# A change to a kernel

A Trainium2 kernel in Tile for eight cores. Each change is traced through the code before it is run; then its result is given, and at the end why.

## The inputs

From the reference program:

~~~python
kernel_name = 'mk_prb_d1_jaxref_r4_b4ee80'
~~~

The reference program's inputs, by name, type and shape, before any split over the cores:

~~~text
L0_attn_x: bfloat16 [2, 2048, 256]
L0_attn_Wq: bfloat16 [256, 256]
L0_attn_Wk: bfloat16 [256, 256]
L0_attn_Wv: bfloat16 [256, 256]
L0_attn_Wo: bfloat16 [256, 256]
L0_attn_bo: bfloat16 [256]
L0_ffn_router_w: bfloat16 [8, 256]
L0_ffn_expert_w1: bfloat16 [8, 1024, 256]
L0_ffn_expert_w2: bfloat16 [8, 256, 1024]
~~~

## The kernel

This version passes the check below.

~~~python
import numpy as np
import ml_dtypes
import concourse.bass as bass
from concourse import mybir
from concourse.libnrt import PhysicalAddress, get_dma_mask_from_physical, logical_to_physical_core_id
BF = mybir.dt.bfloat16
F32 = mybir.dt.float32
U32 = mybir.dt.uint32
AF = mybir.ActivationFunctionType
OP = mybir.AluOpType
AX = mybir.AxisListType
ET = mybir.EngineType
NEG = -1e30
G8 = [list(range(8))]
def input_shard_spec():
    return {}
def pick(mask, used, n):
    out = 0
    for b in range(16):
        if (mask >> b) & 1 and not (used >> b) & 1:
            out |= 1 << b
            n -= 1
            if n == 0:
                return out
    raise AssertionError("not enough DMA engines")
def peers(arm):
    base = arm.logical - arm.logical % 8
    ph = [logical_to_physical_core_id(base + r, arm.node_id_4, trn_type="TRN2") for r in range(8)]
    masks = [get_dma_mask_from_physical(arm.pa.phys, p) for p in ph]
    return arm.logical % 8, [PhysicalAddress.from_phys(p) for p in ph], masks
def plan(masks, ranks, n):
    used, res = 0, {}
    for r in sorted(ranks, key=lambda r: bin(masks[r]).count("1")):
        res[r] = pick(masks[r], used, n)
        used |= res[r]
    return res
def const_bf():
    p = np.arange(128)
    c = {}
    c["ident"] = np.eye(128)
    c["tri"] = (p[:, None] < p[None, :]) * 1.0
    c["ones"] = np.ones((128, 128))
    c["ngti"] = (p[:, None] >= p[None, :]) * -1.0
    c["Pd"] = np.eye(128) - 1 / 256
    c["Po"] = np.full((128, 128), -1 / 256)
    cmN = np.where(p[None, :] > p[:, None], NEG, 0.0)
    c["cmN"] = cmN
    c["bdm"] = (p[:, None] // 16 == p[None, :] // 16) * 1.0
    lm = np.zeros((128, 4, 9))
    for t in range(4):
        for u in range(9):
            lm[:, t, u] = (2 * t + p // 64 < u)
    c["Lm"] = lm.reshape(128, 36)
    c["iotaA"] = np.tile(np.arange(1, 193), (128, 1))
    c["iotaB"] = np.tile(np.concatenate([np.arange(1, 129), np.arange(192, 128, -1)]), (128, 1))
    c["iotaM"] = np.tile(np.concatenate([np.arange(129, 193), np.arange(1, 129)]), (128, 1))
    off, o = {}, 0
    for k, v in c.items():
        off[k] = (o, o + v.shape[1])
        o += v.shape[1]
    return np.concatenate(list(c.values()), 1).astype(ml_dtypes.bfloat16), off
def const_pid():
    p = np.arange(128)
    t = np.zeros((8, 128, 24), np.float32)
    for r in range(8):
        t[r, :, 0] = 192 - p % 64 if r % 2 else 129 + p % 64
        t[r, :, 1] = NEG if r % 4 == 0 else 0.0
        t[r, :, 2 + 4 + (r ^ 1) % 4] = 1.0
        t[r, :, 10:14] = np.arange(4)[None] < r % 4
        t[r, :, 14] = p + 1
        t[r, :, 15:23] = np.arange(8)[None]
    return t
def kernel(tc, ins, outs):
    nc = tc.nc
    V, S, PE, GP, SY = nc.vector, nc.scalar, nc.tensor, nc.gpsimd, nc.sync
    out = outs[0].ap().flatten_outer_dims()
    x = ins["L0_attn_x"].ap().flatten_outer_dims().rearrange("(n p) d -> p n d", p=128)
    cb, off = const_bf()
    cb_d = nc.inline_tensor(cb)
    cp_d = nc.inline_tensor(const_pid())
    import contextlib
    with contextlib.ExitStack() as es:
        sb = es.enter_context(tc.tile_pool(name="sb", bufs=1))
        ps = es.enter_context(tc.tile_pool(name="ps", bufs=2, space=bass.MemoryType.PSUM))
        dr = es.enter_context(tc.tile_pool(name="dr", bufs=1, space=bass.MemoryType.DRAM))
        rm = sb.tile([128, 8, 16], F32, name="rm")
        wsd = sb.tile([128, 8, 4], BF, name="wsd")
        ma = sb.tile([128, 4, 34], F32, name="ma")
        ymO = sb.tile([128, 4, 256], BF, name="ymO")
        ymS = sb.tile([128, 4, 256], BF, name="ymS")
        ydO = sb.tile([128, 2, 256], BF, name="ydO")
        ydS = sb.tile([128, 2, 256], BF, name="ydS")
        full = sb.tile([128, 8, 4, 256], BF, name="full")
        NS = 20
        cc = es.enter_context(tc.collective(replica_groups=G8, shared_outs=[rm[:], wsd[:], ma[:], ymO[:], ymS[:], ydO[:], ydS[:], full[:]], sems=NS))
        def H():
            return ps.tile([128, 2, 512], F32, name="h", tag="h", bufs=2)
        def Gb(dt=F32, tag="g"):
            return ps.tile([128, 512 if dt == F32 else 1024], dt, name="g" if dt == F32 else "gb", tag=tag, bufs=2)
        sched = es.enter_context(tc.manual_schedule())
        pid = SY.partition_id()
        gpid = GP.partition_id()
        C = sb.tile([128, cb.shape[1]], BF, name="C")
        ce = off["Po"][1]
        S.dma_start(out=C[:, 0:ce], in_=cb_d[:, 0:ce])
        xo = sb.tile([128, 5, 256], BF, name="xo")
        SY.dma_start(out=xo[:, 1:5], in_=x[:, bass.ds(pid * 4, 4), :])
        rn = sb.tile([8, 256], BF, name="rn")
        SY.dma_start(out=rn[:], in_=ins["L0_ffn_router_w"][:, :])
        SY.dma_start(out=xo[:, 0:1], in_=x[:, bass.ds((pid * 4 + 31) % 32, 1), :])
        cp = sb.tile([128, 24], F32, name="cp")
        SY.dma_start(out=cp[:], in_=cp_d[bass.ds(pid, 1)].rearrange("o p f -> p (o f)"))
        def c(k):
            a, b = off[k]
            return C[:, a:b]
        ident = c("ident")
        bdm = c("bdm")
        wr = sb.tile([128, 2, 3, 256], BF, name="wr")
        for i, k in enumerate(("Wq", "Wk", "Wv")):
            S.dma_start(out=wr[:, :, i, :], in_=ins["L0_attn_" + k].ap().rearrange("(k p) c -> p k c", p=128))
        S.preload_act_table_set("natural_log_exp_and_others")
        w1n = sb.tile([128, 8, 256], BF, name="w1n")
        SY.dma_start(out=w1n[:], in_=ins["L0_ffn_expert_w1"][bass.ds(pid, 1)].rearrange("o (c p) d -> p (o c) d", p=128))
        SY.dma_start(out=C[:, ce:], in_=cb_d[:, ce:])
        dofs = (pid // 4) * 16
        xf = sb.tile([128, 32, 256], BF, name="xf")
        def load_xf(i):
            d_ = dofs if i < 2 else (gpid // 4) * 16
            o = (16 - d_ if i < 2 else d_) + (i % 2) * 8
            (SY if i < 2 else GP).dma_start(out=xf[:, i * 8:(i + 1) * 8], in_=x[:, bass.ds(o, 8), :])
        load_xf(0)
        load_xf(1)
        w2n = sb.tile([128, 2, 1024], BF, name="w2n")
        def late_loads():
            GP.dma_start(out=w2n[:], in_=w2d)
            load_xf(2)
            load_xf(3)
        w2d = ins["L0_ffn_expert_w2"][bass.ds(gpid, 1)].rearrange("o (c p) f -> p (o c) f", p=128)
        Wo = ins["L0_attn_Wo"].ap()
        woA = sb.tile([128, 256], BF, name="woA")
        woL = sb.tile([128, 256], BF, name="woL")
        SY.dma_start(out=woA[:], in_=Wo[64:192, :])
        SY.dma_start(out=woL[0:64], in_=Wo[0:64, :])
        SY.dma_start(out=woL[64:128], in_=Wo[192:256, :])
        bo = sb.tile([128, 256], BF, name="bo")
        SY.dma_start(out=bo[:], in_=ins["L0_attn_bo"].ap().partition_broadcast(128))
        xb = sb.tile([128, 4, 256], F32, name="xb")
        zt = sb.tile([128, 512], BF, name="zt")
        V.memset(zt[:], 0.0)
        hw = H()
        def warm(tile, n, w=512):
            for i in range(n):
                PE.matmul(tile[:, i % 2, 0:w], lhsT=zt[:, 0:128], rhs=zt[:, 0:w], start=True, stop=True, skip_group_check=True)
        warm(hw, 11)
        qkp = sb.tile([128, 5, 2, 4, 32], BF, name="qkp")
        GP.memset(qkp[:], 0.0)
        GP.memset(qkp[:, :, 1, :, 16:17], 1.0)
        va = sb.tile([128, 5, 4, 17], BF, name="va")
        GP.memset(va[:, :, :, 16:17], 1.0)
        m2 = sb.tile([128, 34], F32, name="m2")
        GP.memset(m2[:], 0.0)
        kcs = sb.tile([128, 2, 9], F32, name="kcs")
        GP.memset(kcs[:], 0.0)
        tmB = sb.tile([64, 9, 128], BF, name="tmB")
        GP.memset(tmB[:], 0.0)
        st6 = sb.tile([128, 5, 6], F32, name="st6")
        mv = sb.tile([128, 5, 2], F32, name="mv")
        xT = sb.tile([128, 2, 5, 128], BF, name="xT")
        rT = sb.tile([128, 2, 8], BF, name="rT")
        lnv = sb.tile([128, 5], F32, name="lnv")
        rstd = sb.tile([128, 5], F32, name="rstd")
        std = sb.tile([128, 5], F32, name="std")
        ngm = sb.tile([128, 5], F32, name="ngm")
        Wc = sb.tile([128, 2, 768], BF, name="Wc")
        px = Gb(BF)
        for k in range(2):
            for t in range(4):
                PE.transpose(px[:, k * 512 + t * 128:k * 512 + (t + 1) * 128], xo[:, 1 + t, k * 128:(k + 1) * 128], ident)
        prt = Gb(BF)
        for k in range(2):
            PE.transpose(prt[:, k * 8:(k + 1) * 8], rn[:, k * 128:(k + 1) * 128], ident[0:8, 0:8])
        for k in range(2):
            PE.transpose(prt[:, 512 + k * 128:512 + (k + 1) * 128], xo[:, 0, k * 128:(k + 1) * 128], ident)
        S.copy(xT[:, 0, 1:5].rearrange("p t q -> p (t q)"), px[:, 0:512])
        S.copy(xT[:, 1, 1:5].rearrange("p t q -> p (t q)"), px[:, 512:1024])
        for t in (1, 2, 3, 4):
            V.bn_stats(st6[:, t], xo[:, t])
        V.tensor_copy(rT[:].rearrange("p k e -> p (k e)"), prt[:, 0:16])
        for t in (1, 2, 3, 4):
            V.bn_aggr(mv[:, t], st6[:, t])
        V.tensor_scalar(lnv[:, 1:5], mv[:, 1:5, 1], 1e-5, None, op0=OP.add)
        S.activation(lnv[:, 1:5], lnv[:, 1:5], AF.Ln)
        S.activation(rstd[:, 1:5], lnv[:, 1:5], AF.Exp, scale=-0.5)
        S.activation(std[:, 1:5], lnv[:, 1:5], AF.Exp, scale=0.5)
        S.copy(xT[:, :, 0], prt[:, 512:768].rearrange("p (k q) -> p k q", k=2))
        V.tensor_scalar(ngm[:, 1:5], mv[:, 1:5, 0], -1.0, None, op0=OP.mult)
        psc = Gb(tag="d")
        for k in range(2):
            PE.matmul(psc[:, 64:72], lhsT=c("ones"), rhs=rT[:, k], start=k == 0, stop=k == 1, skip_group_check=True)
        for t in range(4):
            for k in range(2):
                PE.matmul(psc[:, t * 8:(t + 1) * 8], lhsT=xT[:, k, 1 + t], rhs=rT[:, k], start=k == 0, stop=k == 1, skip_group_check=True)
        def wcen(m):
            hp = H()
            for k in range(2):
                P = c("Pd") if k == m else c("Po")
                PE.matmul(hp[:, 0, 0:384].rearrange("p (a b) -> p a b", a=2), lhsT=P, rhs=wr[:, k, 0:2, 64:256], start=k == 0, stop=k == 1)
            for k in range(2):
                P = c("Pd") if k == m else c("Po")
                PE.matmul(hp[:, 1, 0:192], lhsT=P, rhs=wr[:, k, 2, 64:256], start=k == 0, stop=k == 1, skip_group_check=True)
            for k in range(2):
                P = c("Pd") if k == m else c("Po")
                PE.matmul(hp[:, 1, 192:384].rearrange("p (a b) -> p a b", a=3), lhsT=P, rhs=wr[:, k, :, 0:64], start=k == 0, stop=k == 1, skip_group_check=True)
            S.copy(Wc[:, m].rearrange("p (b c) -> p b c", b=2), hp[:, :, 0:384])
        wcen(0)
        wcen(1)
        w1T = sb.tile([128, 2, 1024], BF, name="w1T")
        w1R = sb.tile([128, 2, 1024], BF, name="w1R")
        pws = []
        for k in range(2):
            pw = Gb(BF)
            for f in range(8):
                PE.transpose(pw[:, f * 128:(f + 1) * 128], w1n[:, f, k * 128:(k + 1) * 128], ident)
            pws.append(pw)
        rs8 = sb.tile([128, 8], F32, name="rs8")
        V.tensor_copy(rs8[:], psc[:, 64:72])
        sc = sb.tile([128, 4, 8], F32, name="sc")
        mx = sb.tile([128, 4, 8], F32, name="mx")
        mi = sb.tile([128, 4, 8], U32, name="mi")
        for t in range(4):
            V.scalar_tensor_tensor(sc[:, t], rs8[:], ngm[:, 1 + t:2 + t], psc[:, t * 8:(t + 1) * 8], op0=OP.mult, op1=OP.add)
        for t in range(4):
            V.max(mx[:, t], sc[:, t])
        for t in range(4):
            V.max_index(mi[:, t], mx[:, t], sc[:, t])
        dz = sb.tile([128, 4], F32, name="dz")
        w12 = sb.tile([128, 2, 4], F32, name="w12")
        mif = sb.tile([128, 4, 2], F32, name="mif")
        oh = sb.tile([128, 2, 4, 8], F32, name="oh")
        sel = sb.tile([128, 4, 8], BF, name="sel")
        msg = sb.tile([128, 8, 16], F32, name="msg")
        msw = sb.tile([128, 8, 4], BF, name="msw")
        we = sb.tile([128, 4, 8], F32, name="we")
        we2 = sb.tile([128, 4, 8], F32, name="we2")
        V.tensor_tensor(dz[:], mx[:, :, 1], mx[:, :, 0], op=OP.subtract)
        V.tensor_copy(mif[:], mi[:, :, 0:2])
        V.tensor_tensor(dz[:], dz[:], rstd[:, 1:5], op=OP.mult)
        S.activation(dz[:], dz[:], AF.Exp)
        for k in range(2):
            S.copy(w1R[:, k], pws[k][:])
        i8 = cp[:, 15:23].unsqueeze(1).to_broadcast([128, 4, 8])
        for j in range(2):
            V.tensor_tensor(oh[:, j], i8, mif[:, :, j:j + 1].to_broadcast([128, 4, 8]), op=OP.is_equal)
        V.tensor_tensor(sel[:], oh[:, 0], oh[:, 1], op=OP.add)
        pp = Gb(tag="d")
        sl = lambda a, b: sel[:, a:b].rearrange("p t e -> p (t e)")
        onesm = c("ones")
        PE.matmul(pp[:, 0:40].rearrange("p (b e) -> p b e", b=5), lhsT=onesm, rhs=sel[:, 0:1].to_broadcast([128, 5, 8]), start=True, stop=False, skip_group_check=True)
        PE.matmul(pp[:, 0:8], lhsT=c("ngti"), rhs=sel[:, 0], start=False, stop=False, skip_group_check=True)
        PE.matmul(pp[:, 8:32], lhsT=c("tri"), rhs=sl(1, 4), start=False, stop=False, skip_group_check=True)
        for j in range(1, 4):
            PE.matmul(pp[:, 8 * (j + 1):40].rearrange("p (b e) -> p b e", e=8), lhsT=onesm, rhs=sel[:, j:j + 1].to_broadcast([128, 4 - j, 8]), start=False, stop=j == 3, skip_group_check=True)
        V.tensor_copy(msg[:, :, 4:8], rstd[:, 1:5].unsqueeze(1).to_broadcast([128, 8, 4]))
        V.scalar_tensor_tensor(msg[:, :, 0:4].rearrange("p e t -> p t e"), pp[:, 0:32].rearrange("p (t e) -> p t e", t=4), 1.0, sel[:], op0=OP.add, op1=OP.mult)
        V.tensor_copy(msg[:, :, 8:16], pp[:, 32:40].unsqueeze(1).to_broadcast([128, 8, 8]))
        V.bn_stats(st6[:, 0], xo[:, 0])
        V.bn_aggr(mv[:, 0], st6[:, 0])
        V.tensor_scalar(lnv[:, 0:1], mv[:, 0, 1:2], 1e-5, None, op0=OP.add)
        S.activation(lnv[:, 0:1], lnv[:, 0:1], AF.Ln)
        S.activation(rstd[:, 0:1], lnv[:, 0:1], AF.Exp, scale=-0.5)
        S.preload_act_table_set("gelu_and_others")
        V.tensor_scalar(w12[:, 0], dz[:], 1.0, None, op0=OP.add)
        V.reciprocal(w12[:, 0], w12[:, 0])
        V.tensor_tensor(w12[:, 1], dz[:], w12[:, 0], op=OP.mult)
        V.tensor_tensor(we[:], oh[:, 0], w12[:, 0].unsqueeze(2).to_broadcast([128, 4, 8]), op=OP.mult)
        V.tensor_tensor(we2[:], oh[:, 1], w12[:, 1].unsqueeze(2).to_broadcast([128, 4, 8]), op=OP.mult)
        V.tensor_tensor(we[:], we[:], we2[:], op=OP.add)
        V.tensor_tensor(msw[:].rearrange("p e t -> p t e"), we[:], std[:, 1:5].unsqueeze(2).to_broadcast([128, 4, 8]), op=OP.mult)
        pad = sb.tile([128, 128], BF, name="pad")
        GP.tensor_copy(pad[:], cp[:, 1:2].to_broadcast([128, 128]))
        def route(src, dst, sem):
            for arm in tc.SwitchCoreId([ET.Pool], n=128):
                me, pa, masks = peers(arm)
                mk = plan(masks, range(8), 2)
                cc.remote_dma_fused([
                    bass.RemoteDMATransfer(dma_engine_mask=mk[r], srcs=[src[:, r]], dsts=[
                        bass.Dst(dst[:, me % 4 + (4 if r // 4 == me // 4 else 0)], rid=pa[r].rid, pnc=pa[r].pnc, write_sem=cc.sems[sem].sem)])
                    for r in range(8)])
            cc.wait_inc(cc.sems[sem], 16, acquire=[dst[:]])
        SEM_O, SEM_S, SEM_D, SEM_W, SEM_F = 2, 3, 4, 5, 6
        route(msg, rm, 0)
        route(msw, wsd, SEM_W)
        late_loads()
        qT = sb.tile([128, 4, 128], BF, name="qT")
        qT2 = sb.tile([128, 4, 128], BF, name="qT2")
        kT = sb.tile([128, 5, 128], BF, name="kT")
        hl = H()
        for t in range(4):
            for k in range(2):
                PE.matmul(hl[:, t // 2, (t % 2) * 192:(t % 2 + 1) * 192], lhsT=xT[:, k, 1 + t], rhs=Wc[:, k, 576:768], start=k == 0, stop=k == 1, skip_group_check=True)
        phl = Gb()
        for k in range(2):
            PE.matmul(phl[:, 0:128], lhsT=xT[:, k, 0], rhs=Wc[:, k, 640:768], start=k == 0, stop=k == 1)
        for t in range(4):
            o = hl[:, t // 2, (t % 2) * 192:(t % 2 + 1) * 192]
            S.activation(qkp[:, 1 + t, :, :, 0:16], o[:, 0:128].rearrange("p (a h e) -> p a h e", a=2, h=4), AF.Copy, scale=rstd[:, 1 + t:2 + t])
        V.tensor_scalar(qkp[:, 0, 1, :, 0:16], phl[:, 0:64].rearrange("p (h e) -> p h e", h=4), rstd[:, 0:1], None, op0=OP.mult)
        V.tensor_scalar(va[:, 0, :, 0:16], phl[:, 64:128].rearrange("p (h e) -> p h e", h=4), rstd[:, 0:1], None, op0=OP.mult)
        qs = sb.tile([128, 4, 192], F32, name="qs")
        qmx = sb.tile([128, 4, 12], F32, name="qmx")
        qe = sb.tile([128, 4, 192], BF, name="qe")
        kE = sb.tile([128, 4, 192], BF, name="kE")
        kw = sb.tile([128, 4, 192], F32, name="kw")
        kR = sb.tile([128, 4, 192], BF, name="kR")
        vg = sb.tile([128, 4, 192], BF, name="vg")
        kp = sb.tile([128, 4, 192], BF, name="kp")
        def gproj(col):
            hq = [Gb(tag="d"), Gb(tag="d")]
            for t in range(4):
                for k in range(2):
                    PE.matmul(hq[t // 2][:, (t % 2) * 192:(t % 2 + 1) * 192], lhsT=xT[:, k, 1 + t], rhs=Wc[:, k, col:col + 192], start=k == 0, stop=k == 1, skip_group_check=True)
            return hq, [hq[t // 2][:, (t % 2) * 192:(t % 2 + 1) * 192] for t in range(4)]
        def nat(w, hh):
            for j in range(2):
                hd = Gb(tag="d")
                h = hh * 2 + j
                for u in range(2):
                    t = w * 2 + u
                    PE.matmul(hd[:, u * 256:(u + 1) * 256], lhsT=qT[h * 32:h * 32 + 16, t], rhs=kT[h * 32:h * 32 + 16, t:t + 2].rearrange("p t q -> p (t q)"), start=u == 0, stop=False, skip_group_check=True)
                PE.matmul(hd[:].rearrange("p (u b k) -> p u b k", u=2, b=2)[:, :, 1], lhsT=ident, rhs=c("cmN").unsqueeze(1).to_broadcast([128, 2, 128]), start=False, stop=w == 1, skip_group_check=True)
                if w == 0:
                    PE.matmul(hd[:, 0:128], lhsT=ident, rhs=pad[:], start=False, stop=True, skip_group_check=True)
                V.tensor_reduce(qkp[:, 1 + w * 2:3 + w * 2, 0, h, 16], hd[:].rearrange("p (u c) -> p u c", u=2), axis=AX.X, op=OP.max, negate=True)
        w2T = sb.tile([128, 8, 256], BF, name="w2T")
        def w1p(m):
            hp = H()
            for j in range(2):
                for k in range(2):
                    PE.matmul(hp[:, j], lhsT=c("Pd") if k == m else c("Po"), rhs=w1R[:, k, j * 512:(j + 1) * 512], start=k == 0, stop=k == 1)
            S.copy(w1T[:, m], hp[:].rearrange("p j c -> p (j c)"))
        def w2t(f2):
            pw = Gb(BF)
            for f in range(4):
                for k in range(2):
                    PE.transpose(pw[:, f * 256 + k * 128:f * 256 + (k + 1) * 128], w2n[:, k, (f2 * 4 + f) * 128:(f2 * 4 + f + 1) * 128], ident)
            (V.tensor_copy if f2 else S.copy)(w2T[:, f2 * 4:f2 * 4 + 4].rearrange("p f d -> p (f d)"), pw[:])
        xgs, wss = {}, {}
        COLS = ((0, 128, 256), (64, 192, 0))
        SS = {}
        PW = {}
        def sbuild(pair):
            a = pair % 2
            for i in (1 - a, a):
                s = pair * 2 + i
                Sx = sb.tile([128, 4, 192], BF, name="Sx", tag="Sx", bufs=8)
                SS[pair, i] = Sx
                for t in (2, 3, 0, 1):
                    V.tensor_scalar(Sx[:, t], c("iotaB") if i else c("iotaM") if a else c("iotaA"), rm[:, s, t:t + 1], rm[:, s, 4 + t:5 + t], op0=OP.is_equal, op1=OP.mult)
        def disp(pair, mid=None):
            a = pair % 2
            cols = COLS[a]
            mo, md, whole = ((0, 64)[a], 0), ((128, 0)[a], 128), 1 - a
            xg = sb.tile([128, 2, 320], BF, name="xg", tag="xg", bufs=4)
            if pair == 0:
                pg = [Gb(), Gb()]
            else:
                hp = H()
                pg = [hp[:, 0], hp[:, 1]]
            for i in (whole, 1 - whole):
                if i != whole and mid is not None:
                    mid()
                for t in (2, 3, 0, 1):
                    for k in range(2):
                        s = pair * 2 + i
                        lt = xf[:, s * 4 + t, k * 128:(k + 1) * 128]
                        st = i == whole and t == 2
                        sp = i != whole and t == 1
                        Sx = SS[pair, i]
                        if i == whole and t >= 2:
                            oc = min(cols[i], cols[2])
                            PE.matmul(pg[k][:, oc:oc + 192], lhsT=lt, rhs=Sx[:, t, :], start=st, stop=False, skip_group_check=True)
                            continue
                        PE.matmul(pg[k][:, cols[i]:cols[i] + 128], lhsT=lt, rhs=Sx[:, t, mo[i]:mo[i] + 128], start=False, stop=sp, skip_group_check=True)
                        if t >= 2:
                            PE.matmul(pg[k][:, cols[2]:cols[2] + 64], lhsT=lt, rhs=Sx[:, t, md[i]:md[i] + 64], start=False, stop=False, skip_group_check=True)
            if pair == 0:
                V.tensor_copy(xg[:, 0], pg[0][:, 0:320])
                V.tensor_copy(xg[:, 1], pg[1][:, 0:320])
            else:
                S.copy(xg[:], hp[:, :, 0:320])
            xgs[pair] = xg
        def slotw(half):
            pws = Gb()
            for a in range(2):
                pair = half * 2 + a
                mo, md = ((0, 64)[a], 0), ((128, 0)[a], 128)
                for i in range(2):
                    for t in range(4):
                        PE.matmul(pws[:, a * 2 + i:a * 2 + i + 1], lhsT=SS[pair, i][:, t, mo[i]:mo[i] + 128], rhs=wsd[:, pair * 2 + i, t:t + 1], start=t == 0, stop=t == 3, skip_group_check=True)
                for i in range(2):
                    for t in (2, 3):
                        PE.matmul(pws[a * 64:(a + 1) * 64, 4:5], lhsT=SS[pair, i][:, t, md[i]:md[i] + 64], rhs=wsd[:, pair * 2 + i, t:t + 1], start=i == 0 and t == 2, stop=i == 1 and t == 3, skip_group_check=True)
            ws = sb.tile([128, 5], F32, name="ws", tag="ws", bufs=2)
            V.tensor_copy(ws[:], pws[:, 0:5])
            wss[half] = ws
        PTs = {}
        def sct(w, hh, hd=None, n=0):
            hd = hd or H()
            warm(hd, n)
            for u in range(2):
                for b in range(2):
                    for j in range(2):
                        h = hh * 2 + j
                        t = w * 2 + u
                        o = (u * 2 + b) * 128
                        PE.matmul(hd[:, j, o:o + 128], lhsT=kT[h * 32:h * 32 + 17, t + b], rhs=qT2[h * 32:h * 32 + 17, t], start=u == 0 and b == 0, stop=w == 1, skip_group_check=True)
            if w == 0:
                for j in range(2):
                    PE.matmul(hd[:, j, 0:128], lhsT=ident, rhs=pad[:], start=False, stop=True, skip_group_check=True)
            PT = sb.tile([128, 2, 512], BF, name="PT", tag="PT", bufs=4)
            S.activation(PT[:], hd[:], AF.Exp, scale=0.25)
            for j in range(2):
                own = PT[:, j].rearrange("p (u b q) -> p u b q", u=2, b=2)[:, :, 1]
                GP.affine_select(out=own, in_=own, pattern=[[0, 2], [1, 128]], compare_op=OP.is_ge, fill=0.0, base=0, channel_multiplier=-1)
            PTs[w, hh] = PT
        hTs, ysbs = {}, {}
        def ffn1(pair, mids={}):
            half, a = pair // 2, pair % 2
            if a == 0:
                hTs[half] = sb.tile([128, 8, 640], BF, name="hT", tag="hT", bufs=2)
                ysbs[half] = sb.tile([128, 5, 256], BF, name="ysb", tag="ysb", bufs=2)
            hT, xg = hTs[half], xgs[pair]
            for f2 in range(4):
                hp = H()
                for j in range(2):
                    f = f2 * 2 + j
                    for k in range(2):
                        PE.matmul(hp[:, j, 0:320], lhsT=w1T[:, k, f * 128:(f + 1) * 128], rhs=xg[:, k], start=k == 0, stop=k == 1)
                S.activation(hT[:, f2 * 2:f2 * 2 + 2, a * 320:(a + 1) * 320], hp[:, :, 0:320], AF.Gelu)
                if f2 in mids:
                    mids[f2]()
        MT = {0: 0, 1: 128, 4: 256, 2: 384, 3: 512}
        def ffn2(half, m):
            hT, ysb, mt = hTs[half], ysbs[half], MT[m]
            py = Gb(tag="d")
            for f in range(8):
                PE.matmul(py[:, 0:256], lhsT=hT[:, f, mt:mt + 128], rhs=w2T[:, f], start=f == 0, stop=f == 7)
            if m % 2:
                S.activation(ysb[:, m], py[:, 0:256], AF.Copy, scale=wss[half][:, m:m + 1])
            else:
                V.tensor_scalar(ysb[:, m], py[:, 0:256], wss[half][:, m:m + 1], None, op0=OP.mult)
        def send(half, which):
            ysb = ysbs[half]
            for arm in tc.SwitchCoreId([ET.Pool], n=128):
                me, pa, masks = peers(arm)
                die = me // 4 if half else 1 - me // 4
                ym, yd = (ymS, ydS) if half else (ymO, ydO)
                sem = cc.sems[(SEM_D if which == 2 else SEM_S) if half else SEM_O].sem
                if which < 2:
                    grp = [die * 4 + which * 2 + i for i in range(2)]
                    mk = plan(masks, grp, 4)
                    cc.remote_dma_fused([
                        bass.RemoteDMATransfer(dma_engine_mask=mk[r], srcs=[ysb[:, r % 4]], dsts=[
                            bass.Dst(ym[:, me % 4], rid=pa[r].rid, pnc=pa[r].pnc, write_sem=sem)]) for r in grp])
                else:
                    grp = [die * 4 + i for i in range(4)]
                    mk = plan(masks, grp, 2)
                    cc.remote_dma_fused([
                        bass.RemoteDMATransfer(dma_engine_mask=mk[r], srcs=[ysb[(r % 4 // 2) * 64:(r % 4 // 2 + 1) * 64, 4]], dsts=[
                            bass.Dst(yd[(me % 2) * 64:(me % 2 + 1) * 64, me % 4 // 2], rid=pa[r].rid, pnc=pa[r].pnc, write_sem=sem)]) for r in grp])
        al = sb.tile([128, 4, 64], BF, name="al")
        LB = sb.tile([128, 512], BF, name="LB")
        AT = sb.tile([128, 512], BF, name="AT")
        avr = sb.tile([128, 2, 2, 4], F32, name="avr")
        def av(w):
            pav = Gb()
            pv4 = pav[:, 0:136].rearrange("p (u h e) -> p u h e", u=2, h=4)
            for hh in range(2):
                for u in range(2):
                    for j in range(2):
                        for b in range(2):
                            o = (u * 2 + b) * 128
                            PE.matmul(pv4[:, u, hh * 2 + j], lhsT=PTs[w, hh][:, j, o:o + 128], rhs=va[:, w * 2 + u + b, hh * 2 + j], start=b == 0, stop=b == 1, skip_group_check=True)
            V.reciprocal(avr[:, w], pv4[:, :, :, 16])
            V.tensor_tensor(al[:, w * 2:w * 2 + 2].rearrange("p u (h e) -> p u h e", h=4), pv4[:, :, :, 0:16], avr[:, w].unsqueeze(3).to_broadcast([128, 2, 4, 16]), op=OP.mult)
        tmA = sb.tile([128, 8, 128], BF, name="tmA")
        ma_w = sb.tile([128, 4, 34], F32, name="mw")
        pre = sb.tile([128, 34], F32, name="pre")
        preA = sb.tile([128, 128], BF, name="preA")
        Lm = c("Lm").rearrange("p (t u) -> p t u", t=4)
        def gtot():
            hA = H()
            for b, n in ((0, 128), (1, 64)):
                for t in range(4):
                    PE.matmul(hA[:, b, t * 128:(t + 1) * 128], lhsT=kp[0:n, t, 0:128], rhs=vg[0:n, t, 0:128], start=True, stop=True, skip_group_check=True)
            gB = Gb()
            for b, n in ((0, 128), (1, 64)):
                for t in range(4):
                    PE.matmul(gB[0:64, (b * 4 + t) * 64:(b * 4 + t + 1) * 64], lhsT=kp[0:n, t, 128:192], rhs=vg[0:n, t, 128:192], start=True, stop=True, skip_group_check=True)
            gk = Gb()
            for t in range(4):
                PE.matmul(gk[:, 0:9], lhsT=kp[:, t, 0:128], rhs=Lm[:, t], start=t == 0, stop=t == 3, skip_group_check=True)
            for t in range(4):
                PE.matmul(gk[0:64, 16:25], lhsT=kp[:, t, 128:192], rhs=Lm[:, t], start=t == 0, stop=t == 3, skip_group_check=True)
            V.tensor_tensor(tmA[:], hA[:].rearrange("p b (t c) -> p (b t) c", t=4), bdm.unsqueeze(1).to_broadcast([128, 8, 128]), op=OP.mult)
            V.tensor_tensor(tmB[:, 0:8, 64:128], gB[0:64].rearrange("p (t c) -> p t c", t=8), bdm[0:64, 0:64].unsqueeze(1).to_broadcast([64, 8, 64]), op=OP.mult)
            V.tensor_copy(kcs[:, 0], gk[:, 0:9])
            V.tensor_copy(kcs[0:64, 1], gk[0:64, 16:25])
            V.tensor_reduce(m2[:, 0:16], tmA[:, 0:4].rearrange("p t (h e) -> p e t h", e=16), axis=AX.XY, op=OP.add)
            V.tensor_reduce(m2[0:64, 17:33], tmB[:, 0:4, 64:128].rearrange("p t (h e) -> p e t h", e=16), axis=AX.XY, op=OP.add)
            V.tensor_copy(m2[:, 16:17], kcs[:, 0, 8:9])
            V.tensor_copy(m2[:, 33:34], kcs[:, 1, 8:9])
            for arm in tc.SwitchCoreId([ET.Pool], n=128):
                me, pa, masks = peers(arm)
                grp = range(me // 4 * 4, me // 4 * 4 + 4)
                mk = plan(masks, grp, 4)
                cc.remote_dma_fused([
                    bass.RemoteDMATransfer(dma_engine_mask=mk[r], srcs=[m2[:]], dsts=[
                        bass.Dst(ma[:, me % 4], rid=pa[r].rid, pnc=pa[r].pnc, write_sem=cc.sems[1].sem)])
                    for r in grp])
            cc.wait_inc(cc.sems[1], 16, acquire=[ma[:]])
        qsm = sb.tile([128, 48], F32, name="qsm")
        qn = sb.tile([128, 4, 192], BF, name="qn")
        qgA = sb.tile([128, 512], BF, name="qgA")
        qgB = sb.tile([64, 512], BF, name="qgB")
        def gq():
            qe3 = qe[:].rearrange("p t (h e) -> p (t h) e", e=16)
            V.tensor_reduce(qsm[:], qe3, axis=AX.X, op=OP.add)
            V.reciprocal(qsm[:], qsm[:])
            GP.tensor_tensor(qn[:].rearrange("p t (h e) -> p (t h) e", e=16), qe3, qsm[:].unsqueeze(2).to_broadcast([128, 48, 16]), op=OP.mult)
        def gpre():
            V.tensor_tensor(ma_w[:], ma[:], cp[:, 10:14].unsqueeze(2).to_broadcast([128, 4, 34]), op=OP.mult)
            V.tensor_reduce(pre[:], ma_w[:].rearrange("p s f -> p f s"), axis=AX.X, op=OP.add)
            V.tensor_tensor(preA[:].rearrange("p (h e) -> p h e", e=16), pre[:, 0:16].unsqueeze(1).to_broadcast([128, 8, 16]), bdm.rearrange("p (h e) -> p h e", e=16), op=OP.mult)
            V.tensor_tensor(tmB[:, 8, 64:128].rearrange("p (h e) -> p h e", e=16), pre[0:64, 17:33].unsqueeze(1).to_broadcast([64, 4, 16]), bdm[0:64, 0:64].rearrange("p (h e) -> p h e", e=16), op=OP.mult)
            V.tensor_scalar(kcs[:, 0], kcs[:, 0], pre[:, 16:17], 1e-6, op0=OP.add, op1=OP.add)
            V.tensor_scalar(kcs[:, 1], kcs[:, 1], pre[:, 33:34], 1e-6, op0=OP.add, op1=OP.add)
            V.reciprocal(kcs[:], kcs[:])
        def gout():
            pqg = Gb(BF)
            for t in range(4):
                PE.transpose(pqg[:, t * 128:(t + 1) * 128], qn[:, t, 0:128], ident)
                PE.transpose(pqg[0:64, 512 + t * 128:512 + (t + 1) * 128], qn[:, t, 128:192], ident)
            V.tensor_tensor(qgA[:].rearrange("p (u q) -> p u q", u=8), pqg[:, 0:512].rearrange("p (u q) -> p u q", u=8), kcs[:, 0, 0:8].unsqueeze(2).to_broadcast([128, 8, 64]), op=OP.mult)
            V.tensor_tensor(qgB[:].rearrange("p (u q) -> p u q", u=8), pqg[0:64, 512:1024].rearrange("p (u q) -> p u q", u=8), kcs[0:64, 1, 0:8].unsqueeze(2).to_broadcast([64, 8, 64]), op=OP.mult)
        def gout2():
            oA = Gb()
            oB = Gb()
            PE.matmul(oA[:], lhsT=preA[:], rhs=qgA[:], start=True, stop=False, skip_group_check=True)
            for t in range(4):
                if t < 3:
                    PE.matmul(oA[:, (t + 1) * 128:512], lhsT=tmA[:, t], rhs=qgA[:, (t + 1) * 128:512], start=False, stop=False, skip_group_check=True)
                PE.matmul(oA[:, t * 128 + 64:(t + 1) * 128], lhsT=tmA[:, 4 + t], rhs=qgA[:, t * 128 + 64:(t + 1) * 128], start=False, stop=t == 3, skip_group_check=True)
            PE.matmul(oB[:], lhsT=tmB[:, 8], rhs=qgB[:], start=True, stop=False, skip_group_check=True)
            for t in range(4):
                if t < 3:
                    PE.matmul(oB[:, (t + 1) * 128:512], lhsT=tmB[:, t], rhs=qgB[:, (t + 1) * 128:512], start=False, stop=False, skip_group_check=True)
                PE.matmul(oB[:, t * 128 + 64:(t + 1) * 128], lhsT=tmB[:, 4 + t], rhs=qgB[:, t * 128 + 64:(t + 1) * 128], start=False, stop=t == 3, skip_group_check=True)
            S.copy(AT[:], oA[:])
            V.tensor_copy(LB[64:128], oB[64:128])
        def lout():
            pl = Gb(BF)
            for t in range(4):
                PE.transpose(pl[0:64, t * 128:(t + 1) * 128], al[:, t], ident)
            V.tensor_copy(LB[0:64], pl[0:64, 0:512])
        cnt = sb.tile([128, 8, 8], F32, name="cnt")
        lim = sb.tile([128, 8], F32, name="lim")
        okm = sb.tile([128, 8, 4], F32, name="okm")
        posb = sb.tile([128, 8, 4], BF, name="posb")
        pT = sb.tile([32, 128], BF, name="pT")
        pd = dr.tile([32, 128], BF, name="pd")
        pB = sb.tile([128, 8, 4, 128], BF, name="pB")
        STm = sb.tile([128, 8, 4, 128], BF, name="STm")
        STd = sb.tile([128, 4, 2, 128], BF, name="STd")
        def posn():
            V.tensor_tensor(cnt[:].rearrange("p e s -> p s e"), rm[:, :, 8:16], cp[:, 2:10].unsqueeze(2).to_broadcast([128, 8, 8]), op=OP.mult)
            V.tensor_reduce(lim[:], cnt[:], axis=AX.X, op=OP.add)
            V.tensor_scalar(lim[:], lim[:], -1.0, 320.0, op0=OP.mult, op1=OP.add)
            V.tensor_scalar(lim[:], lim[:], 192.0, 128.0, op0=OP.min, op1=OP.max)
            V.tensor_tensor(okm[:], msg[:, :, 0:4], lim[:].unsqueeze(2).to_broadcast([128, 8, 4]), op=OP.is_le)
            V.tensor_tensor(posb[:], msg[:, :, 0:4], okm[:], op=OP.mult)
            ppb = Gb(BF)
            PE.transpose(ppb[0:32, 0:128], posb[:].rearrange("p e t -> p (e t)"), ident)
            V.tensor_copy(pT[:], ppb[0:32, 0:128])
            SY.dma_start(out=pd[:], in_=pT[:])
            for h_ in range(2):
                SY.dma_start(out=pB[:, h_ * 4:h_ * 4 + 4].rearrange("p e t q -> p (e t q)"), in_=pd[bass.ds(dofs if h_ else 16 - dofs, 16), :].rearrange("a q -> (a q)").partition_broadcast(128))
        def stb():
            for h_ in range(2):
                V.tensor_scalar(STm[:, h_ * 4:h_ * 4 + 4], pB[:, h_ * 4:h_ * 4 + 4], cp[:, 14:15], None, op0=OP.is_equal)
            pBv = pB[:].rearrange("p (j o) t q -> p j o t q", o=2)
            for o in range(2):
                V.tensor_scalar(STd[o * 64:(o + 1) * 64], pBv[o * 64:(o + 1) * 64, :, o, 2:4], cp[o * 64:(o + 1) * 64, 0:1], None, op0=OP.is_equal)
        res = sb.tile([128, 4, 256], BF, name="res")
        accs, oc = [], []
        def comb0():
            accs.extend([Gb(), Gb()])
            oc.extend([accs[t // 2][:, (t % 2) * 256:(t % 2 + 1) * 256] for t in range(4)])
            for t in range(4):
                PE.matmul(oc[t], lhsT=AT[:, t * 128:(t + 1) * 128], rhs=woA[:], start=t % 2 == 0, stop=False, skip_group_check=True)
                PE.matmul(oc[t], lhsT=LB[:, t * 128:(t + 1) * 128], rhs=woL[:], start=False, stop=False, skip_group_check=True)
        def comb(half, ts, last=False):
            ym, yd = (ymS, ydS) if half else (ymO, ydO)
            for t in ts:
                for e in range(4):
                    PE.matmul(oc[t], lhsT=STm[:, half * 4 + e, t], rhs=ym[:, e], start=False, stop=False, skip_group_check=True)
                if t >= 2:
                    for j in range(2):
                        PE.matmul(oc[t], lhsT=STd[:, half * 2 + j, t - 2], rhs=yd[:, j], start=False, stop=False, skip_group_check=True)
        def cout(b):
            V.tensor_tensor(res[:, 2 * b:2 * b + 2].rearrange("p t d -> p (t d)"), accs[b][:], xb[:, 2 * b:2 * b + 2].rearrange("p t d -> p (t d)"), op=OP.add)
        w1p(0)
        pk = Gb(BF)
        pq = Gb(BF)
        PE.transpose(pk[:, 0:128], qkp[:, 0, 1].rearrange("p h e -> p (h e)"), ident)
        for t in range(1, 5):
            PE.transpose(pk[:, t * 128:(t + 1) * 128], qkp[:, t, 1].rearrange("p h e -> p (h e)"), ident)
            PE.transpose(pq[:, (t - 1) * 128:t * 128], qkp[:, t, 0].rearrange("p h e -> p (h e)"), ident)
        S.copy(kT[:].rearrange("p t q -> p (t q)"), pk[:, 0:640])
        hk, hkt = gproj(192)
        w1p(1)
        for t in range(4):
            o = hl[:, t // 2, (t % 2) * 192:(t % 2 + 1) * 192]
            V.tensor_scalar(va[:, 1 + t, :, 0:16], o[:, 128:192].rearrange("p (h e) -> p h e", h=4), rstd[:, 1 + t:2 + t], None, op0=OP.mult)
        V.tensor_copy(qT[:].rearrange("p t q -> p (t q)"), pq[:, 0:512])
        for t in range(4):
            S.activation(kw[:, t], hkt[t], AF.Copy, scale=rstd[:, 1 + t:2 + t])
        GP.tensor_scalar(kR[:], kw[:], 0.0, None, op0=OP.max)
        sbuild(0)
        disp(0, lambda: nat(0, 0))
        sbuild(1)
        ffn1(0, {1: lambda: nat(0, 1), 2: lambda: disp(1), 3: lambda: nat(1, 0)})
        ffn1(1, {1: lambda: nat(1, 1), 2: lambda: slotw(0)})
        S.preload_act_table_set("natural_log_exp_and_others")
        hv, hvt = gproj(384)
        for b in range(2):
            V.tensor_tensor(vg[:, 2 * b:2 * b + 2], hv[b][:, 0:384].rearrange("p (t c) -> p t c", t=2), rstd[:, 1 + 2 * b:3 + 2 * b].unsqueeze(2).to_broadcast([128, 2, 192]), op=OP.mult)
        pq = Gb(BF)
        for t in range(4):
            PE.transpose(pq[:, t * 128:(t + 1) * 128], qkp[:, 1 + t, 0].rearrange("p h e -> p (h e)"), ident)
        V.tensor_copy(qT2[:].rearrange("p t q -> p (t q)"), pq[:, 0:512])
        S.activation(kE[:], kw[:], AF.Exp)
        w2t(0)
        sct(0, 0)
        w2t(1)
        sct(0, 1)
        hq, hqt = gproj(0)
        def qsub(b):
            q3 = hq[b][:, 0:384].rearrange("p (t h e) -> p (t h) e", t=2, e=16)
            V.tensor_reduce(qmx[:, 2 * b:2 * b + 2].rearrange("p t h -> p (t h)"), q3, axis=AX.X, op=OP.max)
            V.tensor_tensor(qs[:, 2 * b:2 * b + 2].rearrange("p t (h e) -> p (t h) e", e=16), q3, qmx[:, 2 * b:2 * b + 2].rearrange("p t h -> p (t h)").unsqueeze(2).to_broadcast([128, 24, 16]), op=OP.subtract)
        V.scalar_tensor_tensor(kp[:], kE[:], 1.0, kR[:], op0=OP.min, op1=OP.add)
        qsub(0)
        qsub(1)
        sct(1, 0)
        sct(1, 1)
        for t in range(4):
            S.activation(qe[:, t], qs[:, t], AF.Exp, scale=rstd[:, 1 + t:2 + t])
        S.preload_act_table_set("gelu_and_others")
        ffn2(0, 0)
        ffn2(0, 1)
        send(0, 0)
        sbuild(2)
        gtot()
        disp(2)
        ffn2(0, 4)
        send(0, 2)
        av(0)
        av(1)
        ffn1(2)
        gq()
        posn()
        lout()
        gpre()
        sbuild(3)
        ffn2(0, 2)
        ffn2(0, 3)
        send(0, 1)
        cc.wait_inc(cc.sems[SEM_O], 24, acquire=[ymO[:], ydO[:]])
        disp(3)
        gout()
        GP.tensor_tensor(xb[:], xo[:, 1:5], bo[:].unsqueeze(1).to_broadcast([128, 4, 256]), op=OP.add)
        gout2()
        stb()
        slotw(1)
        ffn1(3)
        comb0()
        ffn2(1, 0)
        ffn2(1, 1)
        send(1, 0)
        ffn2(1, 2)
        ffn2(1, 3)
        send(1, 1)
        ffn2(1, 4)
        send(1, 2)
        cc.wait_inc(cc.sems[SEM_S], 16, acquire=[ymS[:]])
        cc.wait_inc(cc.sems[SEM_D], 8, acquire=[ydS[:]])
        comb(0, (0, 1))
        comb(1, (0, 1))
        cout(0)
        comb(0, (2, 3))
        comb(1, (2, 3))
        cout(1)
        for arm in tc.SwitchCoreId([ET.Pool], n=128):
            me, pa, masks = peers(arm)
            m = pick(masks[0], 0, 8)
            for b in range(2):
                if me:
                    cc.remote_dma_fused([bass.RemoteDMATransfer(dma_engine_mask=m, srcs=[res[:, 2 * b:2 * b + 2]], dsts=[
                        bass.Dst(full[:, me, 2 * b:2 * b + 2], rid=pa[0].rid, pnc=pa[0].pnc, write_sem=cc.sems[SEM_F + b * 7 + me - 1].sem)])])
            if me == 0:
                for b in range(2):
                    for r in range(1, 8):
                        cc.wait_inc(cc.sems[SEM_F + b * 7 + r - 1], 8, acquire=[full[:, r, 2 * b:2 * b + 2]])
        for arm in tc.SwitchCoreId([ET.SP, ET.Activation], n=128):
            if arm.logical % 8 == 0:
                for b in range(2):
                    for r in range(8):
                        src = full[:, r, 2 * b:2 * b + 2] if r else res[:, 2 * b:2 * b + 2]
                        o = r * 512 + b * 256
                        (nc.sync if r % 2 else nc.scalar).dma_start(out=out[o:o + 256, :].rearrange("(t p) d -> p t d", p=128), in_=src)
~~~

## The check

Each version is built for the chip and then run in the instruction-level simulator with its race detector on. The run must end, and the outputs must be finite and agree with the reference within bounds. A version can fail by a data race, a semaphore race, a deadlock, NaN or inf, wrong values, a read of memory that it has not written, or a refusal by the build. The simulator fills memory that was never written with NaN and refuses most reads of bytes that still belong to an earlier tile. Tile gives a tile its slot at its first write; tiles of one tag take their slots in the order in which the code first writes them, while other ready work may be reordered; a deadlock over slots is found when the kernel is built.

## Change 1, to the kernel above

~~~diff
--- before.py
+++ after.py
@@ -268,7 +268,6 @@
         V.tensor_scalar(lnv[:, 0:1], mv[:, 0, 1:2], 1e-5, None, op0=OP.add)
         S.activation(lnv[:, 0:1], lnv[:, 0:1], AF.Ln)
         S.activation(rstd[:, 0:1], lnv[:, 0:1], AF.Exp, scale=-0.5)
-        S.preload_act_table_set("gelu_and_others")
         V.tensor_scalar(w12[:, 0], dz[:], 1.0, None, op0=OP.add)
         V.reciprocal(w12[:, 0], w12[:, 0])
         V.tensor_tensor(w12[:, 1], dz[:], w12[:, 0], op=OP.mult)
@@ -314,8 +313,8 @@
         kR = sb.tile([128, 4, 192], BF, name="kR")
         vg = sb.tile([128, 4, 192], BF, name="vg")
         kp = sb.tile([128, 4, 192], BF, name="kp")
-        def gproj(col):
-            hq = [Gb(tag="d"), Gb(tag="d")]
+        def gproj(col, tag="d"):
+            hq = [Gb(tag=tag), Gb(tag=tag)]
             for t in range(4):
                 for k in range(2):
                     PE.matmul(hq[t // 2][:, (t % 2) * 192:(t % 2 + 1) * 192], lhsT=xT[:, k, 1 + t], rhs=Wc[:, k, col:col + 192], start=k == 0, stop=k == 1, skip_group_check=True)
@@ -343,7 +342,7 @@
             for f in range(4):
                 for k in range(2):
                     PE.transpose(pw[:, f * 256 + k * 128:f * 256 + (k + 1) * 128], w2n[:, k, (f2 * 4 + f) * 128:(f2 * 4 + f + 1) * 128], ident)
-            (V.tensor_copy if f2 else S.copy)(w2T[:, f2 * 4:f2 * 4 + 4].rearrange("p f d -> p (f d)"), pw[:])
+            S.copy(w2T[:, f2 * 4:f2 * 4 + 4].rearrange("p f d -> p (f d)"), pw[:])
         xgs, wss = {}, {}
         COLS = ((0, 128, 256), (64, 192, 0))
         SS = {}
@@ -440,12 +439,12 @@
                 if f2 in mids:
                     mids[f2]()
         MT = {0: 0, 1: 128, 4: 256, 2: 384, 3: 512}
-        def ffn2(half, m):
+        def ffn2(half, m, eng=None):
             hT, ysb, mt = hTs[half], ysbs[half], MT[m]
             py = Gb(tag="d")
             for f in range(8):
                 PE.matmul(py[:, 0:256], lhsT=hT[:, f, mt:mt + 128], rhs=w2T[:, f], start=f == 0, stop=f == 7)
-            if m % 2:
+            if m % 2 and eng is None:
                 S.activation(ysb[:, m], py[:, 0:256], AF.Copy, scale=wss[half][:, m:m + 1])
             else:
                 V.tensor_scalar(ysb[:, m], py[:, 0:256], wss[half][:, m:m + 1], None, op0=OP.mult)
@@ -617,54 +616,54 @@
             PE.transpose(pk[:, t * 128:(t + 1) * 128], qkp[:, t, 1].rearrange("p h e -> p (h e)"), ident)
             PE.transpose(pq[:, (t - 1) * 128:t * 128], qkp[:, t, 0].rearrange("p h e -> p (h e)"), ident)
         S.copy(kT[:].rearrange("p t q -> p (t q)"), pk[:, 0:640])
+        for b in range(2):
+            V.tensor_tensor(va[:, 1 + 2 * b:3 + 2 * b, :, 0:16], hl[:, b, 0:384].rearrange("p (t c) -> p t c", t=2)[:, :, 128:192].rearrange("p t (h e) -> p t h e", h=4), rstd[:, 1 + 2 * b:3 + 2 * b].unsqueeze(2).unsqueeze(3).to_broadcast([128, 2, 4, 16]), op=OP.mult)
         hk, hkt = gproj(192)
         w1p(1)
-        for t in range(4):
-            o = hl[:, t // 2, (t % 2) * 192:(t % 2 + 1) * 192]
-            V.tensor_scalar(va[:, 1 + t, :, 0:16], o[:, 128:192].rearrange("p (h e) -> p h e", h=4), rstd[:, 1 + t:2 + t], None, op0=OP.mult)
-        V.tensor_copy(qT[:].rearrange("p t q -> p (t q)"), pq[:, 0:512])
+        S.preload_act_table_set("gelu_and_others")
         for t in range(4):
             S.activation(kw[:, t], hkt[t], AF.Copy, scale=rstd[:, 1 + t:2 + t])
         GP.tensor_scalar(kR[:], kw[:], 0.0, None, op0=OP.max)
         sbuild(0)
-        disp(0, lambda: nat(0, 0))
+        disp(0)
+        V.tensor_copy(qT[:].rearrange("p t q -> p (t q)"), pq[:, 0:512])
         sbuild(1)
-        ffn1(0, {1: lambda: nat(0, 1), 2: lambda: disp(1), 3: lambda: nat(1, 0)})
-        ffn1(1, {1: lambda: nat(1, 1), 2: lambda: slotw(0)})
+        ffn1(0, {1: lambda: nat(0, 0), 3: lambda: disp(1)})
+        nat(0, 1)
+        ffn1(1, {0: lambda: w2t(0), 1: lambda: nat(1, 0), 2: lambda: (w2t(1), slotw(0))})
+        nat(1, 1)
         S.preload_act_table_set("natural_log_exp_and_others")
-        hv, hvt = gproj(384)
+        S.activation(kE[:], kw[:], AF.Exp)
+        pq = Gb(BF)
+        for t in range(4):
+            PE.transpose(pq[:, t * 128:(t + 1) * 128], qkp[:, 1 + t, 0].rearrange("p h e -> p (h e)"), ident)
+        V.tensor_copy(qT2[:].rearrange("p t q -> p (t q)"), pq[:, 0:512])
+        hv, hvt = gproj(384, "g")
         for b in range(2):
             V.tensor_tensor(vg[:, 2 * b:2 * b + 2], hv[b][:, 0:384].rearrange("p (t c) -> p t c", t=2), rstd[:, 1 + 2 * b:3 + 2 * b].unsqueeze(2).to_broadcast([128, 2, 192]), op=OP.mult)
-        pq = Gb(BF)
-        for t in range(4):
-            PE.transpose(pq[:, t * 128:(t + 1) * 128], qkp[:, 1 + t, 0].rearrange("p h e -> p (h e)"), ident)
-        V.tensor_copy(qT2[:].rearrange("p t q -> p (t q)"), pq[:, 0:512])
-        S.activation(kE[:], kw[:], AF.Exp)
-        w2t(0)
         sct(0, 0)
-        w2t(1)
         sct(0, 1)
-        hq, hqt = gproj(0)
+        hq, hqt = gproj(0, "g")
         def qsub(b):
             q3 = hq[b][:, 0:384].rearrange("p (t h e) -> p (t h) e", t=2, e=16)
             V.tensor_reduce(qmx[:, 2 * b:2 * b + 2].rearrange("p t h -> p (t h)"), q3, axis=AX.X, op=OP.max)
             V.tensor_tensor(qs[:, 2 * b:2 * b + 2].rearrange("p t (h e) -> p (t h) e", e=16), q3, qmx[:, 2 * b:2 * b + 2].rearrange("p t h -> p (t h)").unsqueeze(2).to_broadcast([128, 24, 16]), op=OP.subtract)
-        V.scalar_tensor_tensor(kp[:], kE[:], 1.0, kR[:], op0=OP.min, op1=OP.add)
         qsub(0)
         qsub(1)
+        V.scalar_tensor_tensor(kp[:], kE[:], 1.0, kR[:], op0=OP.min, op1=OP.add)
+        ffn2(0, 0)
         sct(1, 0)
+        ffn2(0, 1, V)
+        send(0, 0)
         sct(1, 1)
+        sbuild(2)
         for t in range(4):
             S.activation(qe[:, t], qs[:, t], AF.Exp, scale=rstd[:, 1 + t:2 + t])
         S.preload_act_table_set("gelu_and_others")
-        ffn2(0, 0)
-        ffn2(0, 1)
-        send(0, 0)
-        sbuild(2)
+        ffn2(0, 4)
+        send(0, 2)
         gtot()
         disp(2)
-        ffn2(0, 4)
-        send(0, 2)
         av(0)
         av(1)
         ffn1(2)
~~~

### Trace

1. The diff, hunk by hunk.
 - Hunk 1 drops the gelu table preload after `rstd[:, 0:1]`.
 - Hunk 2 gives `gproj` a `tag`.
 - Hunk 3 puts both `w2T` copies on ScalarE.
 - Hunk 4 gives `ffn2` an `eng`.
 - Hunk 5 replaces four `va` writes by two; moves the gelu preload; moves the `qT` copy after `disp(0)`; takes `nat(0, 0)` out of `disp(0)`; and spreads `nat`, `w2t`, `slotw` and `disp(1)` over the two `ffn1` calls. It moves `kE`, `qT2` and `kp`, puts `hv` and `hq` under tag `g`, and moves `ffn2(0,0)`, `ffn2(0,1)`, `ffn2(0,4)`, both sends and `sbuild(2)` earlier.

2. Table sets. After the removed preload come Copy activations only, and Copy is filler in every set, as the Trainium skill's page on ScalarE states. The Exp of `dz` and of `rstd[:, 0:1]` stand above it. The new preload precedes `kw` (Copy) and the Gelu of `ffn1(0)`; the exp set is active again before `kE`. This closes on those placements.

3. New `va` write. The output `va[:, 1+2b:3+2b, :, 0:16]` is [128,2,4,16]. The input from `hl[:, b, 0:384]`, viewed as t=2, c=192 and cut 128:192, gives [128,2,4,16]; `rstd` is broadcast to the same shape. One input is PSUM and one SBUF, within the one-PSUM-input rule. For b=0 the rows are tokens 1 and 2, for b=1 tokens 3 and 4, matching `hl[:, t // 2, ...]`. The values agree with the old scalars.

4. Tag `h`. The order is hw, wcen(0), wcen(1), `hl`, w1p(0), w1p(1), so w1p(1) takes the slot of `hl`. Its readers are four ScalarE copies into `qkp` and the two `va` writes, which now stand earlier. Neither waits on w1p(1). No cycle there.

5. Tag `g` up to `disp(0)`. Both dtypes default to tag `g`, with `bufs=2`. First writes, with slots 0 and 1: px 0, prt 1, pws[0] 0, pws[1] 1, phl 0, `pk` 1, `pq` 0. Then `disp(0)` has `pg = [Gb(), Gb()]`: pg[0] takes 1, pg[1] takes 0. pg[0] needs `pk` released, which `S.copy(kT...)` does on ScalarE, above. pg[1] needs `pq` released, whose only reader is `V.tensor_copy(qT..., pq[:, 0:512])`.

6. Where is that reader now? In the old code it stood before `sbuild(0)`, so VectorE drained `pq` before touching pg. In the new code VectorE's order is: `va` twice, eight `Sx` builds of `sbuild(0)`, `V.tensor_copy(xg[:, 0], pg[0]...)`, `V.tensor_copy(xg[:, 1], pg[1]...)`, then the `qT` copy.
 The copy into `xg[:, 0]` waits for the last pg[0] matmul, at i = 1 - whole, t = 1. PE issues each t for k=0 and then k=1. Its first matmul (i=whole, t=2, k=0) opens pg[0]; the second (k=1) opens pg[1] and needs slot 0. PE stops there, at its second matmul of `disp(0)`.

7. The loop: PE's pg[1] matmul waits for the release of `pq`; that waits for the `qT` copy; in code order the copy stands behind `xg[:, 0]` and `xg[:, 1]`; these wait for matmuls behind the stopped one. Can another slot serve? No: `bufs=2`, and pg[0] holds slot 1 until `xg[:, 0]`. The cycle is closed if VectorE keeps code order.

8. Could the scheduler lift the `qT` copy? It is ready work, depending only on the transposes into `pq`, so a free scheduler could issue it earlier. But the body runs under `sched = es.enter_context(tc.manual_schedule())`, whose definition is not printed; its name points to code order on each engine. The hand-placed `mids` and `mid` callbacks suit such an order. Under code order the cycle is certain; under lifting it vanishes. This stays open, leaning towards the cycle.

9. Rest of tag `g`. After pg come w2t(0), w2t(1), slotw(0), the second `pq`, hv0, hv1, hq0, hq1. hv0 reuses w2t(1)/slotw order: slotw 0, `pq` 1, hv0 0, hv1 1. Releases are the `ws` copy and the `qT2` copy, both on VectorE before the `vg` products. hq0 and hq1 need those `vg` products, which stand before `qsub`. No second cycle.

10. Tag `d`. hk0 and hk1 are freed by the ScalarE `kw` copies. Each `nat` tile is freed by its own reduce. ffn2(0,0), (0,1) and (0,4) follow, each freed at once by VectorE. `ffn2(0, 1, V)` takes the `V.tensor_scalar` branch with `wss[0][:, 1:2]`, an SBUF pointer; legal.

11. Data order. All four `nat` calls precede the `qT2` transposes, so every `qkp[..., 0, h, 16]` is written. `w2T` is filled during `ffn1(1)`, before ffn2(0,0); `w2n` is loaded in `late_loads()`. `wss[0]` comes from `slotw(0)`, whose `SS` entries come from `sbuild(0)` and `sbuild(1)`. `Sx` has 8 buffers for 8 tiles, so the earlier `sbuild(2)` reuses nothing.

12. Sends. `send(0, 0)` and `send(0, 2)` now precede the `gtot` exchange on Pool. Each receiver still gets the same increments on `SEM_O`, and the wait of 24 is unchanged. Nothing that these two sends read comes from the `gtot` exchange, so moving them makes no core block another.

13. Weighing. Operands, shapes, tables, counts and later slots hold. The one fault is the `qT` copy behind the copies out of pg[1], which takes its slot. With VectorE in code order, that is a slot deadlock found at build, met before anything runs. The forecast is a deadlock, with doubt left by the unseen scheduler mode.

Verdict before the run: it deadlocks (chance of passing: 32 in 100).

### Result

The version deadlocked.

~~~text
concourse.bass_interp.DeadlockException: Deadlock detected!
Tile g_690 (needed by I-692, InstMatmult from kernel.py::380) is waiting for a slot of tag 'g' (without tag= or offset=, a tile's tag is its name) of pool 'ps' (bufs=2); all of that tag's slots are held by g_689, gb_643.
If the tiles on a line above must be live at the same time, raise bufs= for their tag or give some of them another tag.
Core 0, ins I-693, InstMatmult from kernel.py::380 deadlocked waiting for instruction I-692, InstMatmult from kernel.py::380 to start in instruction I-693
Core 0, ins I-694, InstMatmult from kernel.py::380 deadlocked waiting for instruction I-692, InstMatmult from kernel.py::380 to start in instruction I-694
Core 0, ins I-695, InstMatmult from kernel.py::382 deadlocked waiting for instruction I-694, InstMatmult from kernel.py::380 to start in instruction I-695
Core 0, ins I-695, InstMatmult from kernel.py::382 deadlocked waiting for instruction I-693, InstMatmult from kernel.py::380 to start in instruction I-695
Core 0, ins I-696, InstMatmult from kernel.py::382 deadlocked waiting for instruction I-695, InstMatmult from kernel.py::382 to start in instruction I-696
Core 0, ins I-697, InstMatmult from kernel.py::382 deadlocked waiting for instruction I-696, InstMatmult from kernel.py::382 to start in instruction I-697
Core 0, ins I-697, InstMatmult from kernel.py::382 deadlocked waiting for instruction I-695, InstMatmult from kernels/tile_own_c
~~~

## Trying a fix

Steps 5 to 7 found this loop. In the message, I-692 needs g_690, which is pg[1]; the holders are g_689, pg[0], and gb_643, `pq`. The `qT` copy has to precede the `xg` copies; directly before `disp(0)` keeps it behind `sbuild(0)`, as the change wanted.

~~~diff
--- before.py
+++ after.py
@@ -626,6 +626,6 @@
         GP.tensor_scalar(kR[:], kw[:], 0.0, None, op0=OP.max)
         sbuild(0)
+        V.tensor_copy(qT[:].rearrange("p t q -> p (t q)"), pq[:, 0:512])
         disp(0)
-        V.tensor_copy(qT[:].rearrange("p t q -> p (t q)"), pq[:, 0:512])
         sbuild(1)
         ffn1(0, {1: lambda: nat(0, 0), 3: lambda: disp(1)})
~~~

The `qT` copy needs only the transposes into `pq`, which PE issues before `disp(0)`, so VectorE frees the slot before it waits on pg[0]. No tile is added. Later tiles of tags `g`, `d` and `h` are each freed by readers that wait only on earlier PE work. The risk left is a fault in the moved sends or tables that the deadlock hid; none shows in the code. Chance of passing: 88 in 100.

The patched version passed the check.

The run confirms the cure: with the `qT` copy before `disp(0)` no deadlock or other fault showed, though the patched version was not run on a chip. The patch moves one copy and gives up only its place behind `disp(0)`; pg[1] now opens only after the eight builds of `sbuild(0)`, behind which the copy stands on VectorE. Before `sbuild(0)` would serve too. The forecast's "readers that wait only on earlier PE work" is too narrow: VectorE's later readers stand behind `sbuild(0)`, which waits for `rm`.

## Why change 1 failed

The message gives the rule: a tile waits until one of its tag's slots is released. The code gives the order: the reader that frees `pq` must not stand behind work that needs pg[1]. Before the change the `qT` copy ran ahead of `sbuild(0)`, so VectorE reached it without any matmul of `disp(0)`. The deadlock, and the pass after this one move, show that VectorE kept code order here; the definition of `tc.manual_schedule()` is not printed.

On a chip. The build stops while the instructions are being ordered, so no program exists and nothing reaches a chip.

The trace in hindsight. Steps 5 to 7 decided it and hold. Step 8 left open whether the scheduler could lift the `qT` copy; the result settles that it was not lifted.

Step 9 is false in its labels: "slotw 0, `pq` 1, hv0 0, hv1 1". Continuing step 5's alternation after pg[0] 1 and pg[1] 0 gives w2t(0) 1, w2t(1) 0, slotw 1, `pq` 0, hv0 1, hv1 0. Its conclusion about releases is unaffected, and the patched version, which keeps those lines, passed.

Step 12 says that both sends "now precede the `gtot` exchange". `send(0, 0)` already did before the change; only `send(0, 2)` newly does.

To carry over. When a change puts the last reader of a tile behind a block that opens new tiles of the same tag, count the tag's slots at that block and check whether the reader now stands, on its own engine, behind work that needs those new tiles.
